# Naming cleanup across the GNN and FFN builder: the expert-count alias, the per-phase semaphore objects and a constant

A Trainium2 kernel in raw Bass, reviewed for correctness before it was run.

## The reference

~~~python
import numpy as np
import jax
import jax.numpy as jnp
def _softmax(x, axis=-1):
    return jax.nn.softmax(x, axis=axis)
def _gelu(x):
    return jax.nn.gelu(x, approximate=True)
def _silu(x):
    return jax.nn.silu(x)
def _sigmoid(x):
    return jax.nn.sigmoid(x)
def _layernorm(x, axis=-1, eps=1e-05):
    m = jnp.mean(x, axis=axis, keepdims=True)
    v = jnp.var(x, axis=axis, keepdims=True)
    return (x - m) / jnp.sqrt(v + eps)
def _scatter_add(tgt, idx, src, axis=0):
    return tgt.at[idx].add(src)
def _segment_sum(src, seg, n):
    return jax.ops.segment_sum(src, seg, n)
kernel_name = 'mk_gnn_ffn_d1_gnn_r32_d356f4'
def setup_inputs(seed: int=0):
    np.random.seed(seed)
    _w = jnp.asarray
    def _rec_inputs():
        import jax
        import jax.numpy as jnp
        _gk = jax.random.key(seed)
        x = -0.0002117 + 1 * jax.random.normal(jax.random.fold_in(_gk, 1), (10000, 512), jnp.float32)
        src = jax.random.randint(jax.random.fold_in(_gk, 2), (10000,), 0, 10000, jnp.int32)
        dst = jnp.minimum((10000 * jax.random.uniform(jax.random.fold_in(_gk, 3), (10000,)) ** 2.0).astype(jnp.int32), 9999)
        _o = jnp.argsort(dst, stable=True)
        src = src[_o]
        dst = dst[_o]
        return (x, src, dst)
    x, src, dst = _rec_inputs()
    def _L0_gnn_setup():
        import jax, jax.numpy as jnp
        import numpy as np
        N_NODES = 50000
        N_EDGES = 25000
        D = 512
        N_LAYERS = 3
        EPS = 1e-12
        key = jax.random.key(seed)
        ks = jax.random.split(key, 6)
        x = jax.random.normal(ks[0], (N_NODES, D), dtype=jnp.float32)
        src = jax.random.randint(ks[1], (N_EDGES,), 0, N_NODES, dtype=jnp.int64)
        dst = jax.random.randint(ks[2], (N_EDGES,), 0, N_NODES, dtype=jnp.int64)
        scale = 1.0 / np.sqrt(D)
        W_self = jax.random.normal(ks[3], (N_LAYERS, D, D), dtype=jnp.float32) * scale
        W_neigh = jax.random.normal(ks[4], (N_LAYERS, D, D), dtype=jnp.float32) * scale
        b = jax.random.normal(ks[5], (N_LAYERS, D), dtype=jnp.float32) * 0.01
        return {'x': x, 'src': src, 'dst': dst, 'W_self': W_self, 'W_neigh': W_neigh, 'b': b}
    _L0_gnn_all = _L0_gnn_setup()
    _L0_gnn_in = {k: v for k, v in _L0_gnn_all.items() if k in ('W_self', 'W_neigh', 'b')}
    del _L0_gnn_all
    def _L0_ffn_setup():
        import jax, jax.numpy as jnp
        import numpy as np
        EPS = 1e-05
        TOP_K = 2
        def layer_norm(x, g, b):
            m = x.mean(-1, keepdims=True)
            v = ((x - m) ** 2).mean(-1, keepdims=True)
            return (x - m) / jnp.sqrt(v + EPS) * g + b
        key = jax.random.key(seed)
        ks = jax.random.split(key, 8)
        B, S, D, E, H = (8, 512, 512, 8, 64)
        x = jax.random.normal(ks[0], (B, S, D), dtype=jnp.float32)
        Wg = jax.random.normal(ks[1], (D, E), dtype=jnp.float32) * 0.02
        W1 = jax.random.normal(ks[2], (E, D, H), dtype=jnp.float32) * 0.02
        b1 = jnp.zeros((E, H), dtype=jnp.float32)
        W2 = jax.random.normal(ks[3], (E, H, D), dtype=jnp.float32) * 0.02
        b2 = jnp.zeros((E, D), dtype=jnp.float32)
        ln_g = jnp.ones((D,), dtype=jnp.float32)
        ln_b = jnp.zeros((D,), dtype=jnp.float32)
        out_g = jnp.ones((D,), dtype=jnp.float32)
        out_b = jnp.zeros((D,), dtype=jnp.float32)
        return {'x': x, 'Wg': Wg, 'W1': W1, 'b1': b1, 'W2': W2, 'b2': b2, 'ln_g': ln_g, 'ln_b': ln_b, 'out_g': out_g, 'out_b': out_b}
    _L0_ffn_all = _L0_ffn_setup()
    _L0_ffn_in = {k: v for k, v in _L0_ffn_all.items() if k in ('Wg', 'W1', 'b1', 'W2', 'b2', 'ln_g', 'ln_b', 'out_g', 'out_b')}
    del _L0_ffn_all
    return {'x': x, 'src': src, 'dst': dst, 'L0_gnn_W_self': _L0_gnn_in['W_self'], 'L0_gnn_W_neigh': _L0_gnn_in['W_neigh'], 'L0_gnn_b': _L0_gnn_in['b'], 'L0_ffn_Wg': _L0_ffn_in['Wg'], 'L0_ffn_W1': _L0_ffn_in['W1'], 'L0_ffn_b1': _L0_ffn_in['b1'], 'L0_ffn_W2': _L0_ffn_in['W2'], 'L0_ffn_b2': _L0_ffn_in['b2'], 'L0_ffn_ln_g': _L0_ffn_in['ln_g'], 'L0_ffn_ln_b': _L0_ffn_in['ln_b'], 'L0_ffn_out_g': _L0_ffn_in['out_g'], 'L0_ffn_out_b': _L0_ffn_in['out_b']}
def reference(x, src, dst, L0_gnn_W_self, L0_gnn_W_neigh, L0_gnn_b, L0_ffn_Wg, L0_ffn_W1, L0_ffn_b1, L0_ffn_W2, L0_ffn_b2, L0_ffn_ln_g, L0_ffn_ln_b, L0_ffn_out_g, L0_ffn_out_b):
    import jax
    import jax.numpy as jnp
    def _L0_gnn_ref(x, src, dst, W_self, W_neigh, b):
        import jax, jax.numpy as jnp
        import numpy as np
        N_NODES = 50000
        N_EDGES = 25000
        D = 512
        N_LAYERS = 3
        EPS = 1e-12
        n = x.shape[0]
        deg = jax.ops.segment_sum(jnp.ones_like(dst, dtype=x.dtype), dst, num_segments=n)
        deg = jnp.maximum(deg, 1.0)[:, None]
        h = x
        for l in range(N_LAYERS):
            h_neigh = jax.ops.segment_sum(h[src], dst, num_segments=n) / deg
            rst = h @ W_self[l] + h_neigh @ W_neigh[l] + b[l]
            rst = jax.nn.relu(rst)
            nrm = jnp.sqrt(jnp.sum(rst * rst, axis=-1, keepdims=True))
            h = rst / jnp.maximum(nrm, EPS)
        return h
    def _L0_ffn_ref(x, Wg, W1, b1, W2, b2, ln_g, ln_b, out_g, out_b):
        import jax, jax.numpy as jnp
        import numpy as np
        EPS = 1e-05
        TOP_K = 2
        def layer_norm(x, g, b):
            m = x.mean(-1, keepdims=True)
            v = ((x - m) ** 2).mean(-1, keepdims=True)
            return (x - m) / jnp.sqrt(v + EPS) * g + b
        xn = layer_norm(x, ln_g, ln_b)
        logits = jnp.einsum('bsd,de->bse', xn, Wg)
        probs = jax.nn.softmax(logits, axis=-1)
        top_p, top_i = jax.lax.top_k(probs, TOP_K)
        conf = top_p / top_p.sum(-1, keepdims=True)
        h = jax.nn.gelu(jnp.einsum('bsd,edh->bseh', xn, W1) + b1)
        o = jnp.einsum('bseh,ehd->bsed', h, W2) + b2
        sel = jnp.take_along_axis(o, top_i[..., None], axis=2)
        combined = jnp.einsum('bskd,bsk->bsd', sel, conf)
        return layer_norm(x + combined, out_g, out_b)
    x = x + _L0_gnn_ref(_layernorm(x, axis=-1), src, dst, L0_gnn_W_self, L0_gnn_W_neigh, L0_gnn_b)
    x = x + _L0_ffn_ref(_layernorm(x, axis=-1)[None], L0_ffn_Wg, L0_ffn_W1, L0_ffn_b1, L0_ffn_W2, L0_ffn_b2, L0_ffn_ln_g, L0_ffn_ln_b, L0_ffn_out_g, L0_ffn_out_b)[0]
    return x
_drawn_inputs = setup_inputs
def setup_inputs(seed=0):
    import zlib
    import numpy as np
    out = dict(_drawn_inputs(seed))
    spreads = {'L0_ffn_b1': (0.0, 0.8),
     'L0_ffn_b2': (0.0, 0.1),
     'L0_ffn_ln_g': (1.0, 0.6),
     'L0_ffn_ln_b': (0.0, 0.607),
     'L0_ffn_out_g': (1.0, 0.2),
     'L0_ffn_out_b': (0.0, 0.1)}
    factors = {'L0_gnn_b': 4.567, 'L0_ffn_W1': 3.699, 'L0_ffn_W2': 3.44}
    for name, (base, spread) in spreads.items():
        noise = np.random.default_rng([zlib.crc32(name.encode()), seed]).standard_normal(out[name].shape)
        drawn = base * np.exp(spread * noise) if base else spread * noise
        out[name] = jnp.asarray(drawn.astype(out[name].dtype))
    for name, factor in factors.items():
        out[name] = (out[name] * factor).astype(out[name].dtype)
    return out
~~~

## The kernel before

This version passed the check below.

Parts that the change does not touch are left out, as marked.

~~~python
from contextlib import ExitStack
import concourse.bass as bass
from concourse import mybir
ALU = mybir.AluOpType
ACT = mybir.ActivationFunctionType
AX = mybir.AxisListType
F32 = mybir.dt.float32
F16 = mybir.dt.float16
BF16 = mybir.dt.bfloat16
I32 = mybir.dt.int32
U32 = mybir.dt.uint32
P = 128
N = 10000
E = 10000
D = 512
KC = D // P
LAYERS = 3
EXPERTS = 8
HIDDEN = 64
EPT = P - 1
T = -(-E // EPT)
TN = -(-N // P)
NLAST = N - (TN - 1) * P
NP_, NF = 80, N // 80
SLOTS = T * P
N_FIRST = 2
STEP_GATE = 26
STEP_INFO = 16
STEP_SLOTS = 20
STEP_SCATTER = 48
STEP_TABLES = 71
def WSTEP(m):
    return 2 + 4 * (m - N_FIRST)
GRING = 4
BIG = float(1 << 20)
LN_EPS = 1e-5
CARRY = 2.0 ** 14
WUP = 2.0 ** 12
LN_UP = 2.0 ** 10
H_UP = 2.0 ** 14
FF_UP = 2.0 ** 13
Y_LN, Y_H = 2.0 ** 8, 2.0 ** 13
ROOT_D = 22.63
# ... lines 44 to 203 left out
def build(nc, x, src, dst, W_self, W_neigh, b, Wg, W1, b1, W2, b2, ln_g, ln_b, out_g, out_b, out):
    with ExitStack() as ctx:
        def sb(name, shape, dt=F32):
            return ctx.enter_context(nc.sbuf_tensor(name, shape, dt))
        def ps(name, shape, dt=F32):
            return ctx.enter_context(nc.psum_tensor(name, shape, dt))
        def sem(name):
            return ctx.enter_context(nc.semaphore(name))
        def dram(name, shape, dt):
            return nc.dram_tensor(name, shape, dt)
# ... lines 214 to 218 left out
        NAMES = ["n0", "s0", "n1", "s1", "n2", "s2", "w1", "w2"]
        WT = {n: sb(f"w_{n}", [P, 2, KC, D], F16) for n in NAMES}
# ... lines 221 to 271 left out
        G = [sb(f"G{i}", [P, 2 * D], F16) for i in range(2)]
# ... lines 273 to 275 left out
        X = [sb(f"X{i}", [P, D]) for i in range(2)]
        R = [sb(f"R{i}", [P, D]) for i in range(2)]
        RR = [sb(f"RR{i}", [P, D]) for i in range(2)]
        junk = sb("junk", [P, D])
        HH = [sb(f"HH{i}", [P, 2, D], F16) for i in range(2)]
        HT = [sb(f"HT{i}", [P, 2, KC, P], F16) for i in range(2)]
        YB = [sb(f"YB{i}", [P, 2 * D], F16) for i in range(2)]
        SB = [sb(f"SB{i}", [P, D]) for i in range(2)]
# ... lines 284 to 349 left out
        NB = 0
# ... lines 351 to 354 left out
        slotT = view(P * 9, P, 80, U32)
        ndT = view(P * 10, P, 160).rearrange("p (t two) -> p t two", two=2)
        tI = view(P * 12, T, 2 * P).rearrange("p (k two) -> p k two", two=2)
        tA = view(P * 14, T, P)
        tB = view(P * 15, T, P)
        permf = view(P * 16, P, T)
        degf = view(P * 17, P, T)
        M_OF = {"n0": (W_neigh, 0), "s0": (W_self, 0), "n1": (W_neigh, 1), "s1": (W_self, 1),
                "n2": (W_neigh, 2), "s2": (W_self, 2)}
        C = {n: i for i, n in enumerate(NAMES)}
        CG, CB = 8, 9
        FINAL = 10
        NPREP = 10
        ctx.enter_context(nc.allow_non_contiguous_dma(reason="the layernorm's gain and bias, as columns"))
        block = ctx.enter_context(nc.Block())
        EX_ = EXPERTS
        p0, ps_ = NaturalSems(sem), SlotSems(sem)
        ph = [p0, ps_, ps_, ps_]
        f3 = FfnSems(sem)
        def ring(at, n):
            return [area[:, at + D * i:at + D * (i + 1)] for i in range(n)]
        X2 = ring(0, 8)
        YF = ring(8 * D, 8)
        GEL = ring(16 * D, 2)
        HS = ring(18 * D, 2)
        Z = ring(20 * D, 2)
        rawf = raw.rearrange("p a c n -> p (a c n)")
        OUT = [rawf[:, D * i:D * (i + 1)] for i in range(2)]
        FH = [rawf[:, D * (2 + i):D * (3 + i)].bitcast(F16).rearrange("p (a n) -> p a n", a=2) for i in range(2)]
        FT = [rawf[:, D * (4 + i):D * (5 + i)].bitcast(F16).rearrange("p (a c n) -> p a c n", a=2, c=KC)
              for i in range(2)]
        W24 = [sb(f"W24_{i}", [P, 3 * EXPERTS], F16) for i in range(2)]
        WTT = [sb(f"WTT{i}", [3 * EXPERTS, P], F16) for i in range(2)]
        wsc = sb("wsc", [P, 2, 8])
        mv3 = sb("mv3", [P, 2, 2])
        vv = sb("vv", [P, 2, 2])
# ... lines 391 to 397 left out
        psH = psT[1]
        psG = psA[1]
        psO = psS[0]
        psW = psS[1][:, :].bitcast(F16)
        def products(eng, acc, lhs, w, stop=True):
            n = 0
            for c in range(KC):
                for a, bpart in ((0, 0), (0, 1), (1, 0)):
                    mm = eng.matmul(acc, lhs[:, a, c, :], w[:, bpart, c, :], start=(n == 0),
                                    stop=(stop and n == 3 * KC - 1))
                    n += 1
            return mm
        @block.sync
        def _(sp):
            sp.wait_ge(s_epad, 3)
            full = (E // EPT) * EPT
            for to, frm, count in ((eDi, dst, E), (eSi, src, E), (eNi, dst[1:E], E - 1)):
                sp.dma_start(to[0:T - 1, :], frm[0:full].rearrange("(t k) -> t k", k=EPT)).then_inc(s_eload, 16)
                sp.dma_start(to[T - 1:T, 0:count - full], frm[full:count].rearrange("(a k) -> a k", a=1)
                             ).then_inc(s_eload, 16)
            sp.wait_ge(s_infoz, 2)
            sp.dma_start(info.rearrange("(p k) two -> p (k two)", p=NP_), zero).then_inc(s_tinit, 16)
            sp.dma_start(table.rearrange("(p k) two -> p k two", p=T), tinit).then_inc(s_tinit, 16)
            sp.dma_start(bcol[:, :], ln_b.rearrange("(c p) -> p c", p=P)).then_inc(s_bload, 16)
            sp.dma_start(gcol[:, :], ln_g.rearrange("(c p) -> p c", p=P)).then_inc(s_bload, 16)
            for l in range(LAYERS):
                sp.dma_start(bias[:, l, :], b[l, :].partition_broadcast(P)).then_inc(s_bload, 16)
            sp.dma_start(b1b[:, :], b1.rearrange("e h -> (e h)").partition_broadcast(P)).then_inc(s_bload, 16)
            sp.dma_start(ogb[:, :], out_g.partition_broadcast(P)).then_inc(s_bload, 16)
            sp.dma_start(obb[:, :], out_b.partition_broadcast(P)).then_inc(s_bload, 16)
            sp.dma_start(wgr[:, :, :], Wg.rearrange("(c p) e -> p c e", p=P)).then_inc(s_bload, 16)
            for i in range(3):
                sp.dma_start(b2r[EX_ * i:EX_ * (i + 1), :], b2[:, :]).then_inc(s_bload, 16)
            def load_weight(m):
                name = NAMES[m]
                if m >= 2:
                    sp.wait_ge(s_wlo, m - 1)
                    sp.wait_ge(s_whi, m - 1)
                to = raw[:, m % 2, :, :]
                if name == "w1":
                    for c in range(KC):
                        sp.dma_start(to[:, c, :].rearrange("p (e h) -> p e h", e=EX_),
                                     W1[:, c * P:(c + 1) * P, :].rearrange("e p h -> p e h")).then_inc(s_wload[m % 2], 16)
                elif name == "w2":
                    w2f = W2.rearrange("e h d -> (e h) d")
                    for c in range(KC):
                        sp.dma_start(to[:, c, :], w2f[c * P:(c + 1) * P, :]).then_inc(s_wload[m % 2], 16)
                else:
                    w, l = M_OF[name]
                    for c in range(KC):
                        sp.dma_start(to[:, c, :], w[l, c * P:(c + 1) * P, :]).then_inc(s_wload[m % 2], 16)
            load_weight(0)
            load_weight(1)
            s = ph[0]
# ... lines 452 to 489 left out
        def _(pool):
# ... lines 491 to 517 left out
            pool.memset(rowmask[0:1, :], 1.0).then_inc(s_const, 1)
            def columns(index, value, to, limit, rows, i, at, count, copied):
                pool.tensor_copy(cpI[i][0:rows, 0:count], index[0:rows, bass.ds(at, count)]).then_inc(s_scat_cp, 1)
                pool.tensor_copy(cpV[i][0:rows, 0:count, :], value[0:rows, bass.ds(at, count), :]
                                 ).then_inc(s_scat_cp, 1)
                hold(pool, s_const, (s_scat_cp, copied))
                for k in range(count):
                    pool.indirect_dma_start(
                        to[:, :], bass.IndirectOffsetOnAxis(ap=cpI[i][0:rows, k:k + 1], axis=0),
                        cpV[i][0:rows, k, :], None, bounds_check=limit, oob_is_err=False).then_inc(s_sc[i], 16)
            def largest_norm(m):
                pool.wait_ge(s_cmax, m + 1)
                pool.tensor_tensor(nrm[:, m:m + 1], cmax[:, m:m + 1], halfpow[:, 0:1], ALU.pow).then_inc(s_nrm, 1)
            pool.wait_ge(s_tinit, 32)
            pool.wait_ge(s_scat_in, 1)
# ... lines 533 to 566 left out
            for l in (1, 2, 3):
                s = ph[l]
                U = 4
# ... lines 570 to 575 left out
                def gather(t, s=s, l=l):
# ... lines 577 to 580 left out
                    pool.indirect_dma_start(G[i][:, :], None, Yd[l - 1][:, :],
                                            bass.IndirectOffsetOnAxis(ap=idx[0][i][:, 0:1], axis=0),
                                            bounds_check=node_limit, oob_is_err=False).then_inc(s.g[i], 16)
                def by_node(t, s=s, l=l):
                    i = t.slot(2)
# ... lines 586 to 606 left out
                def put_y(t, s=s, l=l):
# ... lines 608 to 612 left out
                    pool.indirect_dma_start(Yd[l][:, :], bass.IndirectOffsetOnAxis(ap=idx[2][i][:, 0:1], axis=0),
                                            YB[i][:, :], None, bounds_check=node_limit, oob_is_err=False
                                            ).then_inc(s.ys[i], 16)
                if l < 3:
# ... lines 617 to 629 left out
                pool.tensor_scalar(nmr[:, i:i + 1], mv3[:, i, 0:1], rs[:, i, 0:1], -1.0, ALU.mult, ALU.mult
                                   ).then_inc(f3.nmr, 1)
            def xob(t):
                t = t.own
                pool.wait_ge(f3.y, (t + 1).n)
                pool.tensor_tensor(X2[t.slot(8)], X2[t.slot(8)], obb[:, :], ALU.add).then_inc(f3.xob, 1)
            def hs_of(t):
                t = t.own
                pool.wait_ge(f3.gel, (t + 1).n)
                pool.wait_ge(f3.w, (t + 1).n)
                after(pool, f3.hlo, (t + -1).n)
                i = t.slot(2)
                pool.tensor_tensor(HS[i].rearrange("p (e h) -> p e h", e=EX_),
                                   GEL[i].rearrange("p (e h) -> p e h", e=EX_),
                                   wv[:, i, :].unsqueeze(2).to_broadcast([P, EX_, HIDDEN]), ALU.mult
                                   ).then_inc(f3.hs, 1)
            def zr_of(t):
                t = t.own
                i = t.slot(2)
                hold(pool, s_const, (f3.aggz, (t + 1).n), (f3.o, (t + -1).n))
                pool.tensor_scalar(zv[:, i:i + 1], zm[:, i, 1:2], LN_EPS, None, ALU.add).then_inc(f3.zv, 1)
                pool.wait_ge(f3.zv, (t + 1).n)
                pool.tensor_tensor(zr[:, i:i + 1], zv[:, i:i + 1], halfpow[:, 1:2], ALU.pow).then_inc(f3.zr, 1)
            def put_out(t):
                t = t.own
                i = t.slot(2)
                if not (isinstance(t.t, int) and t.t < 2):
# ... lines 657 to 659 left out
                pool.indirect_dma_start(out[:, :], bass.IndirectOffsetOnAxis(ap=idx[2][i][:, 0:1], axis=0),
                                        OUT[i], None, bounds_check=node_limit, oob_is_err=False
                                        ).then_inc(f3.out[i], 16)
            run_tiles(pool, 8, T, [(3, rs_of), (4, norm), (-4, zr_of), (-1, hs_of), (-5, put_out), (7, gather),
                                   (5, by_node), (1, xob)], 2)
            for i in range(2):
                pool.wait_ge(f3.out[i], 16 * ((T + 1 - i) // 2))
        @block.scalar
        def _(act):
            act.wait_ge(s_bload, 16 * 12)
            def squares(m):
                name = NAMES[m]
                act.wait_ge(s_wload[m % 2], 64 * (m // 2 + 1))
                if name == "w1":
                    act.wait_ge(s_wgain, 1)
                after(act, s_cn, m)
                act.activation(sqw, raw[:, m % 2, :, :], ACT.Square).then_inc(s_sq, 1)
                if name == "w2":
                    act.activation(sqb2[:, :], b2r[0:EX_, :], ACT.Square).then_inc(s_sqb, 1)
            def weight_hi(m):
                act.wait_ge(s_scale, m + 1)
                act.activation(WT[NAMES[m]][:, 0, :, :], raw[:, m % 2, :, :], ACT.Copy, scale=ups[:, m:m + 1]
                               ).then_inc(s_whi, 1)
            def gate_squares():
                act.wait_ge(s_wgain, 2)
                act.wait_ge(s_cn, 8)
                act.activation(sqw[:, 0, 0:KC * EX_].rearrange("p (c e) -> p c e", c=KC), wgs[:, :, :], ACT.Square
                               ).then_inc(s_sq, 1)
            for m in range(N_FIRST):
                squares(m)
                weight_hi(m)
            s = ph[0]
            def hi0(t):
                i = t.slot(2)
                act.wait_ge(s.rr, (t + 1).n)
                after(act, s.tr, (t + -1).n)
                act.activation(HH[i][:, 0, :], R[i][:, :], ACT.Copy, scale=LN_UP).then_inc(s.hhi, 1)
            def yhi(t, l):
                i = t.slot(2)
# ... lines 699 to 778 left out
            def txc(t):
# ... lines 780 to 782 left out
                after(act, f3.pre, (t + -1).n)
                act.activation(HT[i][:, :, :, :], psX[:, :, :, :], ACT.Copy).then_inc(f3.txc, 1)
            def gelu(t):
                t = t.own
# ... lines 787 to 789 left out
                c = C["w1"]
                act.activation(GEL[i], psY[i][:, :], ACT.Gelu_apprx_tanh, scale=downs[:, c:c + 1]).then_inc(f3.gel, 1)
            def gate(t):
                t = t.own
# ... lines 794 to 797 left out
            def fhi(t):
# ... lines 799 to 801 left out
                after(act, f3.th2, (t + -1).n)
                act.activation(FH[i][:, 0, :], HS[i], ACT.Copy, scale=ups[:, CB:CB + 1]).then_inc(f3.hhi, 1)
            def thc(t):
                t = t.own
# ... lines 806 to 815 left out
        def _(dve):
# ... lines 817 to 873 left out
            link(dve.tensor_scalar(eT1[:, r1], eSC[:, 0:EPT], pm_col[:, 1:2], None, ALU.max))
            link(dve.tensor_tensor(eDEG[:, 1:P], edge_no[0:T, :], eT1[:, r1], ALU.subtract))
            link(dve.memset(eDEG[:, 0:1], 1.0))
            link(dve.tensor_scalar(eSLOT[:, :], eCOL[:, :], tile128[0:T, 0:1], None, ALU.add))
# ... lines 878 to 888 left out
            dve.tensor_copy(srcT[:, :], psA[1][:, 4 * T:5 * T]).then_inc(s_scat_in, 1)
            dve.wait_ge(s_bload, 16 * 12)
            for c in range(KC):
                link(dve.tensor_scalar(bmat[:, c, :], ones[:, :], bcol[:, c:c + 1], None, ALU.mult))
            dve.tensor_scalar(small[:, 0:1], ones[:, 0:1], 1.0, None, ALU.mult).then_inc(s_bm, 1)
            def weight_norm(m):
                dve.wait_ge(s_cn, m + 1)
                link(dve.tensor_reduce(cmax[:, m:m + 1], psA[0][:, :], AX.X, ALU.max))
                dve.tensor_scalar(cmax[:, m:m + 1], cmax[:, m:m + 1], 1e-30, None, ALU.max).then_inc(s_cmax, 1)
            def weight_scale(m):
                scales(m, m + 1).then_inc(s_scale, 1)
            def weight_lo(m):
                dve.wait_ge(s_scale, m + 1)
                dve.wait_ge(s_whi, m + 1)
                parts = WT[NAMES[m]]
                dve.scalar_tensor_tensor(parts[:, 1, :, :].rearrange("p c n -> p (c n)"),
                                         raw[:, m % 2, :, :].rearrange("p c n -> p (c n)"), ups[:, m:m + 1],
                                         parts[:, 0, :, :].rearrange("p c n -> p (c n)"),
                                         ALU.mult, ALU.subtract).then_inc(s_wlo, 1)
            def gain():
                m = C["w1"]
                w = raw[:, m % 2, :, :]
                dve.wait_ge(s_wload[m % 2], 64 * (m // 2 + 1))
                dve.wait_ge(s_ffb, 2)
                link(dve.tensor_tensor(b1b[:, :], psA[1][:, :], b1b[:, :], ALU.add))
                link(dve.tensor_copy(bgb[:, :], psA[0][:, 0:EX_]))
                for c in range(KC):
                    link(dve.tensor_scalar(w[:, c, :], w[:, c, :], gcol[:, c:c + 1], None, ALU.mult))
                dve.tensor_scalar(small[:, 0:1], ones[:, 0:1], 1.0, None, ALU.mult).then_inc(s_wgain, 1)
            def gate_gain():
                for c in range(KC):
                    link(dve.tensor_scalar(wgs[:, c, :], wgr[:, c, :], gcol[:, c:c + 1], None, ALU.mult))
                dve.tensor_scalar(small[:, 0:1], ones[:, 0:1], 1.0, None, ALU.mult).then_inc(s_wgain, 1)
            def gate_norm():
                dve.wait_ge(s_cn, 9)
                link(dve.tensor_reduce(cmax[:, CG:CG + 1], psA[0][:, 0:EX_], AX.X, ALU.max))
                dve.tensor_scalar(cmax[:, CG:CG + 1], cmax[:, CG:CG + 1], 1e-30, None, ALU.max).then_inc(s_cmax, 1)
            def gate_parts():
                link(scales(CG, 9))
                link(dve.tensor_scalar(wg16[:, :, 0:EX_], wgs[:, :, :], ups[:, CG:CG + 1], None, ALU.mult))
                link(dve.scalar_tensor_tensor(wg16[:, :, EX_:2 * EX_], wgs[:, :, :], ups[:, CG:CG + 1],
                                              wg16[:, :, 0:EX_], ALU.mult, ALU.subtract))
                c1 = C["w1"]
                link(dve.tensor_scalar(small[:, 3:4], nrm[:, c1:c1 + 1], ROOT_D, small[:, 2:3], ALU.mult, ALU.add))
                link(dve.tensor_scalar(small[:, 3:4], small[:, 3:4], 1.0, None, ALU.max))
                link(dve.tensor_scalar(expo[:, :], small[:, 3:4].bitcast(U32), 0x7F800000, None, ALU.bitwise_and))
                link(dve.tensor_scalar(downs[:, CB:CB + 1], expo[:, :].bitcast(F32), 0.5 / FF_UP, None, ALU.mult))
                link(dve.tensor_scalar(ups[:, CB:CB + 1].bitcast(U32), expo[:, :], 0x7F800000, None, ALU.bitwise_xor))
                link(dve.tensor_scalar(ups[:, CB:CB + 1], ups[:, CB:CB + 1], FF_UP, None, ALU.mult))
            def bias1_parts():
                c1 = C["w1"]
                link(dve.memset(minus[:, :], 0.0))
                link(dve.memset(minus[0:1, 0:1], -CARRY))
                link(dve.memset(c2row[:, :], CARRY))
                link(dve.tensor_scalar(sq[0:2, 0, :], b1b[0:2, :], ups[0:2, c1:c1 + 1], LN_UP / CARRY, ALU.mult, ALU.mult))
                link(dve.tensor_copy(b1h, sq[0:2, 0, :]))
                link(dve.tensor_tensor(sq[0:2, 1, :], sq[0:2, 0, :], b1h, ALU.subtract))
                link(dve.tensor_scalar(sq[0:2, 2, :], b1h, iden[0:2, 0:1], None, ALU.mult))
                link(dve.scalar_tensor_tensor(b1s[:, :], sq[0:2, 1, :], iden[0:2, 1:2], sq[0:2, 2, :], ALU.mult, ALU.add))
            def last_scales():
                c1, c2 = C["w1"], C["w2"]
                link(dve.tensor_scalar(downs[:, FINAL:FINAL + 1], downs[:, CB:CB + 1], downs[:, c2:c2 + 1], None, ALU.mult))
                link(dve.tensor_scalar(ups[:, CB:CB + 1], ups[:, CB:CB + 1], 0.5, None, ALU.mult))
                for c in (CG, c1):
                    link(dve.tensor_scalar(downs[:, c:c + 1], downs[:, c:c + 1], 1.0 / LN_UP, None, ALU.mult))
                for name in ("s1", "s2"):
                    c = C[name]
                    link(dve.tensor_scalar(downs[:, c:c + 1], downs[:, c:c + 1], 1.0 / H_UP, None, ALU.mult))
            def bias2_parts():
                c2 = C["w2"]
                link(dve.tensor_scalar(b2h, b2r[:, :], ups[0:24, c2:c2 + 1], None, ALU.mult))
                lo24 = sq[0:24, 1, :]
                hi24 = sq[0:24, 2, :]
                link(dve.scalar_tensor_tensor(lo24, b2r[:, :], ups[0:24, c2:c2 + 1], b2h, ALU.mult, ALU.subtract))
                link(dve.tensor_scalar(hi24, b2h, rowmask[:, 0:1], None, ALU.mult))
                link(dve.tensor_scalar(small[0:24, 4:5], rowmask[:, 0:1], -1.0, 1.0, ALU.mult, ALU.add))
# ... lines 965 to 993 left out
            def turn(t, l):
# ... lines 995 to 997 left out
                after(dve, s.sp, (t + -1).n)
                dve.tensor_copy(HT[i][:, :, :, :], psT[i][:, :, :, :]).then_inc(s.ht, 1)
            def ylo(t, l):
                s = ph[l]
# ... lines 1002 to 1035 left out
            def slots_by_node():
# ... lines 1037 to 1039 left out
                link(dve.tensor_tensor(nSL, nSL, nI[:, :, 0], ALU.add))
                dve.tensor_scalar(nDG, nI[:, :, 1], 1.0, None, ALU.max).then_inc(s_tab, 1)
            def slots_turned():
                dve.wait_ge(s_tabp, 5)
# ... lines 1044 to 1084 left out
            def carry_lo(t, l):
# ... lines 1086 to 1090 left out
                dve.scalar_tensor_tensor(G[o][0:1, D:2 * D], psA[0 if l == 3 else i][0:1, :], 1.0 / CARRY,
                                         G[o][0:1, 0:D], ALU.mult, ALU.subtract).then_inc(s.clo, 1)
            def combine(t, l):
                s = ph[l]
# ... lines 1095 to 1111 left out
            def sum_floor(t, l):
# ... lines 1113 to 1116 left out
                up = 1.0 if l == 3 else H_UP ** -2
                dve.tensor_scalar(ssm[:, i:i + 1], ss[:, i:i + 1], 1e-24, up, ALU.max, ALU.mult).then_inc(s.ss, 1)
            def hlo(t, l):
                s = ph[l]
                i = t.slot(2)
                dve.wait_ge(s.hhi, (t + 1).n)
                dve.scalar_tensor_tensor(HH[i][:, 1, :], RR[i][:, :], scl[:, i:i + 1], HH[i][:, 0, :],
                                         ALU.mult, ALU.subtract).then_inc(s.hlo, 1)
            for l in (1, 2):
                run_tiles(dve, 4, T, [(5, lambda t, l=l: one_hot(t, l)), (2, lambda t, l=l: hlo(t, l)), (0, lambda t, l=l: ylo(t, l)),
# ... lines 1127 to 1161 left out
                dve.wait_ge(f3.recx, (t + 1).n)
                dve.tensor_scalar(vv[:, i, 1:2], vinv[:, i:i + 1], mv3[:, i, 1:2], LN_EPS, ALU.mult, ALU.add
                                  ).then_inc(f3.v2, 1)
            def xlo(t):
                t = t.own
                i, q = t.slot(2), t.slot(8)
                dve.wait_ge(f3.xhi, (t + 1).n)
                dve.scalar_tensor_tensor(HH[i][:, 1, :], YF[q], r2s[:, i:i + 1], HH[i][:, 0, :],
                                         ALU.mult, ALU.subtract).then_inc(f3.xlo, 1)
            def logits(t):
                t = t.own
                dve.wait_ge(f3.pre, (t + 1).n)
                dve.scalar_tensor_tensor(wsc[:, t.slot(2), :], psG[:, 0:EX_], downs[:, CG:CG + 1], bgb[:, :],
                                         ALU.mult, ALU.add).then_inc(f3.logit, 1)
            def largest(t):
                t = t.own
                i = t.slot(2)
                hold(dve, s_const, (f3.logit, (t + 1).n))
                dve.max(gv[:, i, 0:8], wsc[:, i, :]).then_inc(f3.top, 1)
            def largest_index(t):
                t = t.own
                i = t.slot(2)
                hold(dve, s_const, (f3.top, (t + 1).n))
                dve.max_index(gi[:, i, :], gv[:, i, 0:8], wsc[:, i, :]).then_inc(f3.topi, 1)
            def gap(t):
                t = t.own
                i = t.slot(2)
                dve.tensor_scalar(gv[:, i, 8:9], gv[:, i, 0:1], gv[:, i, 1:2], None, ALU.subtract).then_inc(f3.lg, 1)
            def index_float(t):
                t = t.own
# ... lines 1192 to 1206 left out
            def hot_difference(t):
# ... lines 1208 to 1210 left out
                dve.scalar_tensor_tensor(gv[:, i, 32:40], gv[:, i, 16:24], 2.0, gv[:, i, 24:32],
                                         ALU.mult, ALU.subtract).then_inc(f3.hotd, 1)
            def confidences(t):
                t = t.own
                i = t.slot(2)
                dve.wait_ge(f3.th, (t + 1).n)
                dve.wait_ge(f3.hotd, (t + 1).n)
                after(dve, f3.hs, (t + -1).n)
                dve.scalar_tensor_tensor(wv[:, i, :], gv[:, i, 32:40], gv[:, i, 9:10], gv[:, i, 24:32],
                                         ALU.mult, ALU.add).then_inc(f3.w, 1)
            def conf_hi(t):
                t = t.own
                i = t.slot(2)
                dve.wait_ge(f3.w, (t + 1).n)
                after(dve, f3.th2, (t + -1).n)
                dve.tensor_scalar(W24[i][:, 0:16].rearrange("p (a e) -> p a e", a=2),
                                  wv[:, i, :].unsqueeze(1).to_broadcast([P, 2, EX_]), ups[:, CB:CB + 1], None,
                                  ALU.mult).then_inc(f3.z24, 1)
            def conf_lo(t):
                t = t.own
                i = t.slot(2)
                dve.wait_ge(f3.z24, (t + 1).n)
                dve.scalar_tensor_tensor(W24[i][:, 16:24], wv[:, i, :], ups[:, CB:CB + 1], W24[i][:, 0:8],
                                         ALU.mult, ALU.subtract).then_inc(f3.w24, 1)
            def flo(t):
                t = t.own
                i = t.slot(2)
                dve.wait_ge(f3.hhi, (t + 1).n)
                dve.scalar_tensor_tensor(FH[i][:, 1, :], HS[i], ups[:, CB:CB + 1], FH[i][:, 0, :],
                                         ALU.mult, ALU.subtract).then_inc(f3.hlo, 1)
            def zf(t):
                t = t.own
                i, q = t.slot(2), t.slot(8)
                dve.wait_ge(f3.cmb, (t + 1).n)
                dve.scalar_tensor_tensor(Z[i], psO[:, :], downs[:, FINAL:FINAL + 1], YF[q], ALU.mult, ALU.add
                                         ).then_inc(f3.z, 1)
            def z_stats(t):
# ... lines 1248 to 1254 left out
            def z_gain(t):
                t = t.own
                i = t.slot(2)
                dve.wait_ge(f3.aggz, (t + 1).n)
                dve.scalar_tensor_tensor(Z[i], Z[i], zm[:, i, 0:1], ogb[:, :], ALU.subtract, ALU.mult
                                         ).then_inc(f3.o1, 1)
            def result(t):
# ... lines 1262 to 1278 left out
        def _(pe):
# ... lines 1280 to 1288 left out
            for k, a in enumerate((eCOL, eSLOT, eDEG, eDST, eSRC)):
                mm = tp(psA[1][:, k * T:(k + 1) * T], a, T)
            mm.then_inc(s_tabp, 1)
            pe.wait_ge(s_bm, 1)
            def bias_products():
                m = C["w1"]
                pe.wait_ge(s_wload[m % 2], 64 * (m // 2 + 1))
                for c in range(KC):
                    mm = pe.matmul(psA[1][:, :], bmat[:, c, :], raw[:, m % 2, c, :], start=(c == 0), stop=(c == KC - 1))
                mm.then_inc(s_ffb, 1)
                pe.wait_ge(s_cmax, m)
                for c in range(KC):
                    mm = pe.matmul(psA[0][:, 0:EX_], bmat[:, c, :], wgr[:, c, :], start=(c == 0), stop=(c == KC - 1))
                mm.then_inc(s_ffb, 1)
            def square_sums(m):
                name = NAMES[m]
                pe.wait_ge(s_sq, m + 1)
                after(pe, s_cmax, m)
                for c in range(KC):
                    mm = pe.matmul(psA[0][:, :], ones16[:, :], sqw[:, c, :], start=(c == 0),
                                   stop=(c == KC - 1 and name != "w2"))
                if name == "w2":
                    pe.wait_ge(s_sqb, 1)
                    mm = pe.matmul(psA[0][:, :], ones16[0:EX_, :], sqb2[:, :], start=False, stop=True)
                mm.then_inc(s_cn, 1)
            def gate_sums():
                pe.wait_ge(s_sq, 9)
                pe.wait_ge(s_cmax, 8)
                for c in range(KC):
                    mm = pe.matmul(psA[0][:, 0:EX_], ones16[:, :], sqw[:, 0, EX_ * c:EX_ * (c + 1)], start=(c == 0),
                                   stop=(c == KC - 1))
                mm.then_inc(s_cn, 1)
            def counts_before():
                pe.wait_ge(s_tab, 4)
                pe.wait_ge(s_wgain, 1)
                pe.matmul(psA[1][0:NP_, 0:1], upper[0:NP_, 0:NP_], small[0:NP_, 5:6], start=True, stop=True)
                pe.matmul(psA[1][0:NP_, 1:1 + 2 * T], smat, iu, start=True, stop=True).then_inc(s_tabp, 1)
            def turn_nodes():
                pe.wait_ge(s_tab, 5)
                for k, a in enumerate((nSL, node_no[:, :], nDG)):
                    mm = tp(psA[1][0:NF, k * NP_:(k + 1) * NP_], a, NP_)
                mm.then_inc(s_tabp, 1)
            def turn_slots():
                pe.wait_ge(s_tab, 6)
# ... lines 1333 to 1337 left out
            def turn(t, l):
# ... lines 1339 to 1343 left out
                for a in range(2):
                    for c in range(KC):
                        mm = pe.transpose(psT[i][:, a, c, :], HH[i][:, a, c * P:(c + 1) * P], iden16[:, :])
                mm.then_inc(s.tr, 1)
            def neigh(t, l):
                s = ph[l]
                i = t.slot(2)
                pe.wait_ge(s.ht, (t + 1).n)
                after(pe, s.ylo, (t + -1).n)
                products(pe, psY[i][:, :], HT[i], WT[f"n{l}"]).then_inc(s.y, 1)
            def own(t, l):
                s = ph[l]
                i = t.slot(2)
                after(pe, s.sev, (t + -1).n)
                products(pe, psS[i][:, :], HT[i], WT[f"s{l}"]).then_inc(s.sp, 1)
            run_plan(pe, 2, TN, [(0, lambda t: neigh(t, 0)), (1, lambda t: turn(t, 0)), (0, lambda t: own(t, 0))],
                     [(WSTEP(m) + 1, square_sums, m) for m in range(N_FIRST, len(NAMES))]
# ... lines 1361 to 1365 left out
            def aggregate(t, l):
# ... lines 1367 to 1377 left out
                acc = psA[0 if l == 3 else i][:, :]
                pe.matmul(acc, Sm[g][:, :], G[g][:, 0:D], start=True, stop=False)
                pe.matmul(acc, Sm[g][:, :], G[g][:, D:2 * D], start=False, stop=True).then_inc(s.agg, 1)
            for l in (1, 2):
                run_tiles(pe, 4, T, [(0, lambda t, l=l: neigh(t, l)), (1, lambda t, l=l: turn(t, l)),
                                     (0, lambda t, l=l: own(t, l)), (3, lambda t, l=l: aggregate(t, l))], l - 1)
            def up(t):
                t = t.own
                i = t.slot(2)
                pe.wait_ge(f3.txc, (t + 1).n)
                after(pe, f3.gel, (t + -1).n)
                products(pe, psY[i][:, :], HT[i], WT["w1"], stop=False)
                pe.matmul(psY[i][:, :], c2row[:, :], b1s[:, :], start=False, stop=True)
                after(pe, f3.logit, t.t)
                mm = products(pe, psG[:, 0:EX_], HT[i], wg16.rearrange("p c (a e) -> p a c e", a=2))
                mm.then_inc(f3.pre, 1)
            def turn_h(t):
                t = t.own
                i = t.slot(2)
                pe.wait_ge(f3.hhi, (t + 1).n)
                pe.wait_ge(f3.hlo, (t + 1).n)
                pe.wait_ge(f3.w24, (t + 1).n)
                after(pe, f3.thc, t.t)
                after(pe, f3.wtt, t.t)
                pe.transpose(psW[0:24, 0:P], W24[i][:, :], iden16[:, :])
                for a in range(2):
                    for c in range(KC):
                        mm = pe.transpose(psH[:, a, c, :], FH[i][:, a, c * P:(c + 1) * P], iden16[:, :])
                mm.then_inc(f3.th2, 1)
            def turn_x(t):
                t = t.own
# ... lines 1409 to 1412 left out
                for a in range(2):
                    for c in range(KC):
                        mm = pe.transpose(psX[:, a, c, :], HH[i][:, a, c * P:(c + 1) * P], iden16[:, :])
                mm.then_inc(f3.tx, 1)
            def down(t):
                t = t.own
# ... lines 1419 to 1421 left out
                after(pe, f3.z, t.t)
                products(pe, psO[:, :], FT[i], WT["w2"], stop=False)
                pe.matmul(psO[:, :], WTT[i][:, :], b2s[:, :], start=False, stop=True).then_inc(f3.cmb, 1)
            def carry_rest(t):
                if isinstance(t.t, int) and t.t == T - 1:
# ... lines 1427 to 1430 left out
                pe.matmul(psA[0][:, :], minus[:, :], G[o][:, 0:D], start=False, stop=True,
                          skip_group_check=True).then_inc(f3.rest, 1)
            s = ph[3]
            run_tiles(pe, 8, T, [(4, lambda t: aggregate(t, 3)), (-4, down), (-3, turn_h), (0, up), (4, carry_rest),
                                 (1, turn_x)], 2)
_INS = ['x', 'src', 'dst', 'L0_gnn_W_self', 'L0_gnn_W_neigh', 'L0_gnn_b', 'L0_ffn_Wg', 'L0_ffn_W1', 'L0_ffn_b1',
        'L0_ffn_W2', 'L0_ffn_b2', 'L0_ffn_ln_g', 'L0_ffn_ln_b', 'L0_ffn_out_g', 'L0_ffn_out_b']
_OUTS = [((N, D), 'float32')]
def kernel(**inputs):
# ... lines 1440 to 1445 left out
    for name in _INS:
        a = _np.ascontiguousarray(inputs[name])
        arrays[f"in_{name}_dram"] = a
        args.append(nc.dram_tensor(f"in_{name}_dram", a.shape, _mybir.dt.from_np(a.dtype), kind="ExternalInput").ap())
    for i, (shape, dtype) in enumerate(_OUTS):
        dt = _mybir.dt.from_np(_np.dtype(dtype))
        args.append(nc.dram_tensor(f"out_{i}_dram", shape, dt, kind="ExternalOutput").ap())
# ... lines 1453 to 1456 left out
~~~

## The change

The edit tidies names in `build` without altering the instruction streams. The local alias `EX_` gives way to the module constant `EXPERTS` on every engine, and the local `NPREP` is dropped. The two short-lived names `p0` and `ps_` are replaced by one named `slot_sems` object and an inline `NaturalSems(sem)` in the `ph` list. Shapes, waits, increments and numerics are meant to stay as they were.

~~~diff
--- before.py
+++ after.py
@@ -363,14 +363,12 @@
                 "n2": (W_neigh, 2), "s2": (W_self, 2)}
         C = {n: i for i, n in enumerate(NAMES)}
         CG, CB = 8, 9
         FINAL = 10
-        NPREP = 10
         ctx.enter_context(nc.allow_non_contiguous_dma(reason="the layernorm's gain and bias, as columns"))
         block = ctx.enter_context(nc.Block())
-        EX_ = EXPERTS
-        p0, ps_ = NaturalSems(sem), SlotSems(sem)
-        ph = [p0, ps_, ps_, ps_]
+        slot_sems = SlotSems(sem)
+        ph = [NaturalSems(sem), slot_sems, slot_sems, slot_sems]
         f3 = FfnSems(sem)
         def ring(at, n):
             return [area[:, at + D * i:at + D * (i + 1)] for i in range(n)]
         X2 = ring(0, 8)
@@ -426,18 +424,18 @@
             sp.dma_start(ogb[:, :], out_g.partition_broadcast(P)).then_inc(s_bload, 16)
             sp.dma_start(obb[:, :], out_b.partition_broadcast(P)).then_inc(s_bload, 16)
             sp.dma_start(wgr[:, :, :], Wg.rearrange("(c p) e -> p c e", p=P)).then_inc(s_bload, 16)
             for i in range(3):
-                sp.dma_start(b2r[EX_ * i:EX_ * (i + 1), :], b2[:, :]).then_inc(s_bload, 16)
+                sp.dma_start(b2r[EXPERTS * i:EXPERTS * (i + 1), :], b2[:, :]).then_inc(s_bload, 16)
             def load_weight(m):
                 name = NAMES[m]
                 if m >= 2:
                     sp.wait_ge(s_wlo, m - 1)
                     sp.wait_ge(s_whi, m - 1)
                 to = raw[:, m % 2, :, :]
                 if name == "w1":
                     for c in range(KC):
-                        sp.dma_start(to[:, c, :].rearrange("p (e h) -> p e h", e=EX_),
+                        sp.dma_start(to[:, c, :].rearrange("p (e h) -> p e h", e=EXPERTS),
                                      W1[:, c * P:(c + 1) * P, :].rearrange("e p h -> p e h")).then_inc(s_wload[m % 2], 16)
                 elif name == "w2":
                     w2f = W2.rearrange("e h d -> (e h) d")
                     for c in range(KC):
@@ -638,11 +636,11 @@
                 pool.wait_ge(f3.gel, (t + 1).n)
                 pool.wait_ge(f3.w, (t + 1).n)
                 after(pool, f3.hlo, (t + -1).n)
                 i = t.slot(2)
-                pool.tensor_tensor(HS[i].rearrange("p (e h) -> p e h", e=EX_),
-                                   GEL[i].rearrange("p (e h) -> p e h", e=EX_),
-                                   wv[:, i, :].unsqueeze(2).to_broadcast([P, EX_, HIDDEN]), ALU.mult
+                pool.tensor_tensor(HS[i].rearrange("p (e h) -> p e h", e=EXPERTS),
+                                   GEL[i].rearrange("p (e h) -> p e h", e=EXPERTS),
+                                   wv[:, i, :].unsqueeze(2).to_broadcast([P, EXPERTS, HIDDEN]), ALU.mult
                                    ).then_inc(f3.hs, 1)
             def zr_of(t):
                 t = t.own
                 i = t.slot(2)
@@ -674,17 +672,17 @@
                     act.wait_ge(s_wgain, 1)
                 after(act, s_cn, m)
                 act.activation(sqw, raw[:, m % 2, :, :], ACT.Square).then_inc(s_sq, 1)
                 if name == "w2":
-                    act.activation(sqb2[:, :], b2r[0:EX_, :], ACT.Square).then_inc(s_sqb, 1)
+                    act.activation(sqb2[:, :], b2r[0:EXPERTS, :], ACT.Square).then_inc(s_sqb, 1)
             def weight_hi(m):
                 act.wait_ge(s_scale, m + 1)
                 act.activation(WT[NAMES[m]][:, 0, :, :], raw[:, m % 2, :, :], ACT.Copy, scale=ups[:, m:m + 1]
                                ).then_inc(s_whi, 1)
             def gate_squares():
                 act.wait_ge(s_wgain, 2)
                 act.wait_ge(s_cn, 8)
-                act.activation(sqw[:, 0, 0:KC * EX_].rearrange("p (c e) -> p c e", c=KC), wgs[:, :, :], ACT.Square
+                act.activation(sqw[:, 0, 0:KC * EXPERTS].rearrange("p (c e) -> p c e", c=KC), wgs[:, :, :], ACT.Square
                                ).then_inc(s_sq, 1)
             for m in range(N_FIRST):
                 squares(m)
                 weight_hi(m)
@@ -910,9 +908,9 @@
                 w = raw[:, m % 2, :, :]
                 dve.wait_ge(s_wload[m % 2], 64 * (m // 2 + 1))
                 dve.wait_ge(s_ffb, 2)
                 link(dve.tensor_tensor(b1b[:, :], psA[1][:, :], b1b[:, :], ALU.add))
-                link(dve.tensor_copy(bgb[:, :], psA[0][:, 0:EX_]))
+                link(dve.tensor_copy(bgb[:, :], psA[0][:, 0:EXPERTS]))
                 for c in range(KC):
                     link(dve.tensor_scalar(w[:, c, :], w[:, c, :], gcol[:, c:c + 1], None, ALU.mult))
                 dve.tensor_scalar(small[:, 0:1], ones[:, 0:1], 1.0, None, ALU.mult).then_inc(s_wgain, 1)
             def gate_gain():
@@ -920,15 +918,15 @@
                     link(dve.tensor_scalar(wgs[:, c, :], wgr[:, c, :], gcol[:, c:c + 1], None, ALU.mult))
                 dve.tensor_scalar(small[:, 0:1], ones[:, 0:1], 1.0, None, ALU.mult).then_inc(s_wgain, 1)
             def gate_norm():
                 dve.wait_ge(s_cn, 9)
-                link(dve.tensor_reduce(cmax[:, CG:CG + 1], psA[0][:, 0:EX_], AX.X, ALU.max))
+                link(dve.tensor_reduce(cmax[:, CG:CG + 1], psA[0][:, 0:EXPERTS], AX.X, ALU.max))
                 dve.tensor_scalar(cmax[:, CG:CG + 1], cmax[:, CG:CG + 1], 1e-30, None, ALU.max).then_inc(s_cmax, 1)
             def gate_parts():
                 link(scales(CG, 9))
-                link(dve.tensor_scalar(wg16[:, :, 0:EX_], wgs[:, :, :], ups[:, CG:CG + 1], None, ALU.mult))
-                link(dve.scalar_tensor_tensor(wg16[:, :, EX_:2 * EX_], wgs[:, :, :], ups[:, CG:CG + 1],
-                                              wg16[:, :, 0:EX_], ALU.mult, ALU.subtract))
+                link(dve.tensor_scalar(wg16[:, :, 0:EXPERTS], wgs[:, :, :], ups[:, CG:CG + 1], None, ALU.mult))
+                link(dve.scalar_tensor_tensor(wg16[:, :, EXPERTS:2 * EXPERTS], wgs[:, :, :], ups[:, CG:CG + 1],
+                                              wg16[:, :, 0:EXPERTS], ALU.mult, ALU.subtract))
                 c1 = C["w1"]
                 link(dve.tensor_scalar(small[:, 3:4], nrm[:, c1:c1 + 1], ROOT_D, small[:, 2:3], ALU.mult, ALU.add))
                 link(dve.tensor_scalar(small[:, 3:4], small[:, 3:4], 1.0, None, ALU.max))
                 link(dve.tensor_scalar(expo[:, :], small[:, 3:4].bitcast(U32), 0x7F800000, None, ALU.bitwise_and))
@@ -1170,9 +1168,9 @@
                                          ALU.mult, ALU.subtract).then_inc(f3.xlo, 1)
             def logits(t):
                 t = t.own
                 dve.wait_ge(f3.pre, (t + 1).n)
-                dve.scalar_tensor_tensor(wsc[:, t.slot(2), :], psG[:, 0:EX_], downs[:, CG:CG + 1], bgb[:, :],
+                dve.scalar_tensor_tensor(wsc[:, t.slot(2), :], psG[:, 0:EXPERTS], downs[:, CG:CG + 1], bgb[:, :],
                                          ALU.mult, ALU.add).then_inc(f3.logit, 1)
             def largest(t):
                 t = t.own
                 i = t.slot(2)
@@ -1223,9 +1221,9 @@
                 i = t.slot(2)
                 dve.wait_ge(f3.w, (t + 1).n)
                 after(dve, f3.th2, (t + -1).n)
                 dve.tensor_scalar(W24[i][:, 0:16].rearrange("p (a e) -> p a e", a=2),
-                                  wv[:, i, :].unsqueeze(1).to_broadcast([P, 2, EX_]), ups[:, CB:CB + 1], None,
+                                  wv[:, i, :].unsqueeze(1).to_broadcast([P, 2, EXPERTS]), ups[:, CB:CB + 1], None,
                                   ALU.mult).then_inc(f3.z24, 1)
             def conf_lo(t):
                 t = t.own
                 i = t.slot(2)
@@ -1297,9 +1295,9 @@
                     mm = pe.matmul(psA[1][:, :], bmat[:, c, :], raw[:, m % 2, c, :], start=(c == 0), stop=(c == KC - 1))
                 mm.then_inc(s_ffb, 1)
                 pe.wait_ge(s_cmax, m)
                 for c in range(KC):
-                    mm = pe.matmul(psA[0][:, 0:EX_], bmat[:, c, :], wgr[:, c, :], start=(c == 0), stop=(c == KC - 1))
+                    mm = pe.matmul(psA[0][:, 0:EXPERTS], bmat[:, c, :], wgr[:, c, :], start=(c == 0), stop=(c == KC - 1))
                 mm.then_inc(s_ffb, 1)
             def square_sums(m):
                 name = NAMES[m]
                 pe.wait_ge(s_sq, m + 1)
@@ -1308,15 +1306,15 @@
                     mm = pe.matmul(psA[0][:, :], ones16[:, :], sqw[:, c, :], start=(c == 0),
                                    stop=(c == KC - 1 and name != "w2"))
                 if name == "w2":
                     pe.wait_ge(s_sqb, 1)
-                    mm = pe.matmul(psA[0][:, :], ones16[0:EX_, :], sqb2[:, :], start=False, stop=True)
+                    mm = pe.matmul(psA[0][:, :], ones16[0:EXPERTS, :], sqb2[:, :], start=False, stop=True)
                 mm.then_inc(s_cn, 1)
             def gate_sums():
                 pe.wait_ge(s_sq, 9)
                 pe.wait_ge(s_cmax, 8)
                 for c in range(KC):
-                    mm = pe.matmul(psA[0][:, 0:EX_], ones16[:, :], sqw[:, 0, EX_ * c:EX_ * (c + 1)], start=(c == 0),
+                    mm = pe.matmul(psA[0][:, 0:EXPERTS], ones16[:, :], sqw[:, 0, EXPERTS * c:EXPERTS * (c + 1)], start=(c == 0),
                                    stop=(c == KC - 1))
                 mm.then_inc(s_cn, 1)
             def counts_before():
                 pe.wait_ge(s_tab, 4)
@@ -1388,9 +1386,9 @@
                 after(pe, f3.gel, (t + -1).n)
                 products(pe, psY[i][:, :], HT[i], WT["w1"], stop=False)
                 pe.matmul(psY[i][:, :], c2row[:, :], b1s[:, :], start=False, stop=True)
                 after(pe, f3.logit, t.t)
-                mm = products(pe, psG[:, 0:EX_], HT[i], wg16.rearrange("p c (a e) -> p a c e", a=2))
+                mm = products(pe, psG[:, 0:EXPERTS], HT[i], wg16.rearrange("p c (a e) -> p a c e", a=2))
                 mm.then_inc(f3.pre, 1)
             def turn_h(t):
                 t = t.own
                 i = t.slot(2)
~~~

## The check

The check is the build for the chip, then a run in the instruction-level simulator with its race detector on. The run must end, and the outputs must be finite and agree with the reference within bounds. The ways it can end:

A. it passes
B. a data race: two accesses to the same memory (SBUF, PSUM or DRAM) that nothing orders, a PSUM bank conflict among them
C. a semaphore race: a wait that different increments can meet, or an increment or clear that is not ordered with a wait and can change what the wait sees
D. deadlock or hang: instructions wait on each other for ever, whether the build finds the cycle, the simulator stops, or the run times out
E. NaN or inf turns up in an output or on the way
F. wrong values: finite, but they differ from the reference by more than the check allows
G. a read of memory that was never written or still holds another tile's data, or an access out of bounds
H. the build refuses the kernel: no space, an operand or instruction that the hardware rules do not allow, or a check of the builder such as low-precision accumulation
I. the chip stops the program with an error

## The review, before the run

**Semaphore objects (highest risk).** Before, `p0, ps_ = NaturalSems(sem), SlotSems(sem)` fed `ph = [p0, ps_, ps_, ps_]`. Now `slot_sems = SlotSems(sem)` is built once and `ph = [NaturalSems(sem), slot_sems, slot_sems, slot_sems]`.

The three slot phases must share one object. Their waits run on cumulative counts: `run_tiles(pe, 4, T, ..., l - 1)` for layers 1 and 2, then a final `2` for the run with `s = ph[3]`. If the semaphore pool had room for them, three calls to `SlotSems(sem)` would have restarted the counts at zero and hung layer 2. The new list repeats one name, so `ph[1] is ph[2] is ph[3]` still holds.

**Allocation order.** Slot semaphores are now allocated before the natural ones, which only permutes hardware indices. The number of `sem(...)` calls is unchanged, so pressure on the semaphore pool is the same. Every visible wait reaches a semaphore through an attribute (`s.tr`, `s.g[i]`, `f3.w`) or a local name (`s_bload`), never through a number. `FfnSems(sem)` still follows both.

**Expert alias.** `EX_` was assigned `EXPERTS`, and `EXPERTS = 8` at module level. Nothing shown rebinds it inside `build`; `W24` and `WTT` already used `3 * EXPERTS` there. Each replaced slice, with numbers:
- `b2r[EXPERTS * i:EXPERTS * (i + 1), :]` covers rows 0–8, 8–16 and 16–24, matching the 24 rows used in `bias2_parts`.
- The `w1` load splits 512 columns as e=8, h=64, the same on both sides of the DMA.
- `hs_of` broadcasts `[P, 8, 64]` against the 8×64 views of `HS` and `GEL`.
- `gate_squares` writes columns 0–32 of `sqw[:, 0, ...]`. `gate_sums` reads four groups of eight from the same range, after `s_sq` reaches 9.
- `gate_parts` fills `wg16` columns 0–8 and 8–16, and `up` still reads them with `a e` and `a=2`.
- `conf_hi` writes 16 columns as 2×8; `conf_lo` writes the last 8 of 24.
- `gain`, `gate_norm`, `logits` and `bias_products` touch PSUM columns 0–8 as before.

**Counts.** `s_bload` gets 2 (columns) + 3 (`bias`) + 3 (`b1b`, `ogb`, `obb`) + 1 (`wgr`) + 3 (`b2r`) = 12 DMAs, or 192. That equals `16 * 12`, awaited in full by ScalarE and VectorE. Each weight load is four DMAs, 64, matching `64 * (m // 2 + 1)`. `s_ffb` gets two increments in `bias_products` against the wait of 2 in `gain`. None of these lines changed apart from the spelling of 8.

**PSUM.** The `start` and `stop` flags, accumulator tensors and order of matmul groups are untouched. The waits that hand over `psA[0]` and `psA[1]`, `s_cn`, `s_cmax` and `s_ffb` among them, are unchanged, so no new bank conflict or lost accumulation can appear.

**Buffers in flight, numerics, memory.** No tensor is added, resized or moved. No ring depth, tile lag, scale or dtype changes. The earlier version passed the simulator and race detector, and the instructions this one emits should differ only in semaphore indices.

**Least trusted place.** The removed names: a surviving use of `EX_`, `p0`, `ps_` or `NPREP` in a part not shown would raise a NameError while building. Every visible `EX_` line is in the diff, across sync, pool, scalar, vector and tensor blocks. Visible phase code uses `ph[...]` only. `NPREP` has no visible reader, and it was assigned after the early SBUF allocations, so as a local of `build` it could not have sized those. The replacement is uniform over five engine blocks, which makes a missed use unlikely. A shadowing hazard in the other direction is absent: `slot_sems` collides with no visible name and is not the class `SlotSems`.

Chances: A 95%, B 0.5%, C 0.5%, D 0.5%, E 0.2%, F 0.5%, G 0.3%, H 2.3%, I 0.2%.

Forecast: A.

## The result

The version passed the check.

## Which parts matter

Each of these was run through the same check:

- the change without its part at lines 367 to 430 (from `NPREP = 10`) of the kernel before: passed the check

## Why

The edit replaces a name by the value it already held and keeps the sharing of semaphore objects. The full change passed the check. It also passed with the part at lines 367 to 430 left as it was.

**Shared semaphores of the slot phases.** The old line was `ph = [p0, ps_, ps_, ps_]`. The new one is `ph = [NaturalSems(sem), slot_sems, slot_sems, slot_sems]`, and `SlotSems(sem)` is still called once. So `ph[1]`, `ph[2]` and `ph[3]` are one object, and increments from one layer still count in the next.

In the calls printed in full, the last argument of `run_tiles` is `l - 1` for layers 1 and 2, and `2` for the last run. The FFN helpers printed in full call `t = t.own` before they use `f3`, while `neigh` and `own` use `t` directly on `ph[l]`. This suggests that slot counts run on over the layers and `f3` counts start from zero.

A list such as `[NaturalSems(sem), SlotSems(sem), SlotSems(sem), SlotSems(sem)]` would look just as tidy. It would allocate more semaphores and, if the semaphore pool had room for them, would probably leave layer 2 waiting for counts its fresh semaphores never reach (not run).

**Order of construction.** The old code built the natural semaphores first; the new code builds the slot ones first. The run without this part keeps the old order and the full change has the new one, and both passed. The order therefore does not matter to this check.

**The expert count.** `EX_ = EXPERTS` bound 8, and each replaced use keeps its form. `b2r[EXPERTS * i:EXPERTS * (i + 1), :]` covers rows 0 to 8, 8 to 16 and 16 to 24. The `wg16` halves are columns 0 to 8 and 8 to 16, which `up` reads with `a=2`. `gate_squares` writes columns 0 to 32 and `gate_sums` reads four groups of eight there. The run without the part has `EX_` in the `b2r` load and `EXPERTS` in the later blocks; its pass agrees with the two being equal.

A near slip is the module name `E`, which is 10000 edges. Then `e=E` could not divide 512 columns, and `b2r` would be sliced far past its rows (not run).

**Removed names.** A surviving use of `EX_`, `p0`, `ps_` or `NPREP` would raise a NameError when the build executes it, unless a left-out line of the module defines the same name. The full change built and ran, so no executed line needs them from `build`. A use in code that is never executed would not show.

**Counts beside the edited lines.** On the printed lines `s_bload` receives 2 + 3 + 3 + 1 + 3 = 12 DMAs, which is 192. Both `act.wait_ge(s_bload, 16 * 12)` and `dve.wait_ge(s_bload, 16 * 12)` ask for the whole total. The edit to the `b2r` load keeps its three trips; one trip fewer would leave the count at 176 and both waits unmet (not run).

The evidence does not settle whether the two emitted programs are identical apart from semaphore indices, because neither is printed. The bodies of `SlotSems`, `NaturalSems` and `run_tiles` are left out, so what sharing protects against is inferred.

## On a chip

The pass does not show this build running on a chip, and the swapped construction order may give semaphores other hardware indices; nothing shown tests whether that matters there. By the code, waits, increments and PSUM start flags are unchanged, so the edit itself gives no visible reason for the chip to behave differently from the earlier version.

## The review in hindsight

The forecast was right. The deciding step was to ask whether the three slot phases still share one object, answered with "The new list repeats one name, so `ph[1] is ph[2] is ph[3]` still holds." The numerical walk then covered most of the replaced uses of `EX_`, and the total of 12 DMAs on `s_bload` is correct. The walk is headed "Each replaced slice" but passes over `b2r[0:EXPERTS, :]` in `squares`, `ones16[0:EXPERTS, :]` in `square_sums`, and the PSUM outputs `psA[0][:, 0:EXPERTS]` in `gate_sums` and `psG[:, 0:EXPERTS]` in `up`; these keep their form too.

One statement was firmer than the printed code allows. The review said that three calls "would have restarted the counts at zero and hung layer 2", but the body of `run_tiles` is left out, so that is an inference from its last argument, and was not run.

For `NPREP` it argued that an assignment after the early SBUF allocations could not have sized them. That is true but does not exclude a later read in a left-out line. The successful build closes that for every executed line. The review did name a surviving name as the least trusted place, and H, a refused build, has the largest chance after A.

## What to carry to other kernels

When a cleanup renames objects that carry state, such as groups of semaphores, check identity as well as names: count the constructor calls before and after, and see which phases share one object. When an alias is replaced by a constant, check that the alias had that value and was not rebound, then put the number into each slice and split. For removed names, search every engine block, and remember that a successful build clears only the lines it executes.
